# A change to a kernel

A Trainium2 kernel in raw Bass. Each change is traced through the code before it is run; then its result is given, and at the end why.

## The inputs

From the reference program:

~~~python
kernel_name = 'mk_seq_postln_d2_jaxref_r8_15b184'
~~~

The reference program's inputs, by name, type and shape:

~~~text
L0_attn_x: float32 [4, 1024, 128]
L0_attn_Wqkv: float32 [384, 128]
L0_attn_Wout: float32 [128, 128]
L0_ffn_Wg: float32 [8, 128]
L0_ffn_W1: float32 [8, 256, 128]
L0_ffn_W2: float32 [8, 256, 128]
L0_ffn_W3: float32 [8, 128, 256]
L1_attn_w_qkv: float32 [384, 128]
L1_attn_w_out: float32 [128, 128]
L1_attn_b_out: float32 [128]
L1_ffn_rW1: float32 [128, 256]
L1_ffn_rb1: float32 [256]
L1_ffn_rW2: float32 [256, 4]
L1_ffn_rb2: float32 [4]
L1_ffn_We1: float32 [4, 128, 512]
L1_ffn_be1: float32 [4, 512]
L1_ffn_We2: float32 [4, 512, 128]
L1_ffn_be2: float32 [4, 128]
~~~

## The kernel

This version passes the check below. Parts that the changes do not touch are left out, as marked.

~~~python
from contextlib import ExitStack
import numpy as np
import concourse.bass as bass
from concourse import mybir
ALU = mybir.AluOpType
ACT = mybir.ActivationFunctionType
AXX = mybir.AxisListType.X
F32 = mybir.dt.float32
F32R = mybir.dt.float32r
U32 = mybir.dt.uint32
P = 128
B, T, D, H = 4, 1024, 128, 16
DK = D // H
NTOK = B * T
CH = 512
TPC = CH // P
CPB = T // CH
KT = T // P
NT = NTOK // P
HG = 4
G = H // HG
NG = B * G
SLOT = 32
E0, F0 = 8, 256
E1, F1 = 4, 512
NH = E0 * F0 // P
# ... lines 27 to 30 left out
NS = 2
NP = 4
AHEAD = 3
VW = P + SLOT
# ... lines 35 to 38 left out
        for kt in range(KT if not causal else (qc + 1) * TPC):
# ... lines 40 to 44 left out
class Layer:
    def __init__(self, n, sem):
        self.n = n
# ... lines 48 to 67 stand in the diff
        self.v_staged = sem(f"l{n}_v_staged")
        self.scores_ready = sem(f"l{n}_scores_ready")
        self.exp_done = sem(f"l{n}_exp_done")
        self.act_hi = sem(f"l{n}_act_hi")
        self.dve_hi = sem(f"l{n}_dve_hi")
        self.dve_lo = sem(f"l{n}_dve_lo")
        self.pool_lo = sem(f"l{n}_pool_lo")
# ... lines 75 to 78 left out
        self.spare_free = sem(f"l{n}_spare_free")
        self.chain = sem(f"l{n}_chain")
        self.normed = sem(f"l{n}_normed")
# ... lines 82 to 100 stand in the diff
        if s < 0:
            return (i - 1, s + self.S) if prev else None
        if s >= self.S:
            return (i + 1, s - self.S) if nxt else None
        return i, s
class Chain:
    def __init__(self, eng, sem):
        self.eng, self.sem, self.base, self.n = eng, sem, 0, 0
    def at(self, base):
        self.base, self.n = base, 0
    def link(self, ins, apart=None):
        self.n += 1
        ins.then_inc(self.sem, 1)
        self.eng.wait_ge(self.sem, self.base + self.n)
        if apart is not None:
            self.eng.sem_inc(apart, 1)
def build_program(nc, d, out):
    with ExitStack() as ctx:
        def sb(name, shape, dt=F32):
            return ctx.enter_context(nc.sbuf_tensor(name, shape, dt))
        def sem(name):
            return ctx.enter_context(nc.semaphore(name))
        bank = [ctx.enter_context(nc.psum_tensor(f"bank{i}", [P, CH], F32)) for i in range(4)]
        score = [ctx.enter_context(nc.psum_tensor(f"score{i}", [P, 2, CH], F32)) for i in range(NS)]
        hbank = [score[0][:, 0, :], score[0][:, 1, :], score[1][:, 0, :], score[1][:, 1, :]]
        ident = sb("ident", [P, P])
        tri = sb("tri", [P, P])
        expert_row = sb("expert_row", [2 * E0, E0, P], F32R)
        iota8 = sb("iota8", [P, E0])
        w_qkv0 = sb("w_qkv0", [P, 3, P])
        w_qkv1 = sb("w_qkv1", [P, 5, P])
        w_o = [sb(f"w_o{n}", [P, D]) for n in range(2)]
        b_o1 = sb("b_o1", [P, D])
# ... lines 134 to 138 left out
        rb2 = sb("rb2", [P, E1])
        be1 = sb("be1", [P, NH])
        be2 = sb("be2", [2 * E0, D])
        x_tm = sb("x_tm", [P, NT, D])
        v_all = sb("v_all", [P, NT, D])
# ... lines 144 to 158 left out
        with ExitStack() as overlay:
            def osb(name, shape, dt=F32):
                return overlay.enter_context(nc.sbuf_tensor(name, shape, dt))
            k_st = [osb(f"k_st{p}", [P, HG, T], F32R) for p in range(2)]
            q_st = [osb(f"q_st{p}", [P, T], F32R) for p in range(2)]
            v_st = osb("v_st", v_st_shape, F32R)
            probs = [osb(f"probs{p}", [P, 2, CH]) for p in range(NP)]
            p_hi = [osb(f"p_hi{p}", [P, 2, CH], F32R) for p in range(NP)]
            p_lo = [osb(f"p_lo{p}", [P, 2, CH], F32R) for p in range(NP)]
            o_sb = osb("o_sb", [P, CH])
            o_lo = osb("o_lo", [P, TPC, HG, DK])
            o_sum = osb("o_sum", [P, TPC, HG, DK])
            o_rcp = osb("o_rcp", [P, TPC, HG])
            negmax_h = osb("negmax_h", [P, KT, HG, 2])
# ... lines 173 to 178 stand in the diff
            xt = [osb(f"xt{i}", [P, CH]) for i in range(2)]
            xt2 = xt[1]
            x_hi = [osb(f"x_hi{i}", [P, CH], F32R) for i in range(2)]
# ... lines 182 to 207 stand in the diff
        we2_loaded = sem("we2_loaded")
        rows_ready = sem("rows_ready")
        w_upper = sem("w_upper")
        w_lower = sem("w_lower")
# ... lines 212 to 220 stand in the diff
                self.x_turned = sem(f"st{n}_x_turned")
                self.xt_ready = sem(f"st{n}_xt_ready")
                self.qkv_ready = sem(f"st{n}_qkv_ready")
                self.halves_hi = sem(f"st{n}_halves_hi")
                self.halves_lo = sem(f"st{n}_halves_lo")
                self.v_saved = sem(f"st{n}_v_saved")
# ... lines 227 to 233 stand in the diff
                self.o_turned = sem(f"st{n}_o_turned")
                self.ot_ready = sem(f"st{n}_ot_ready")
# ... lines 236 to 269 left out
                    self.xt2_ready = sem("st1_xt2_ready")
                else:
# ... lines 272 to 283 stand in the diff
            return i // G, i % G
        def o_bank(L, qc):
            return bank[qc] if L.causal else bank[0]
        def pe_max_job(pe, L, i, p, m):
            qt, j, half = m // (HG * 2), m // 2 % HG, m % 2
            pe.wait_ge(L.smax_free, i * L.max_jobs + m + 1)
            nc.tensor.matmul(bank[1 + m % 2][:, :], q_st[p][:, qt * P:(qt + 1) * P],
# ... lines 291 to 298 stand in the diff
                                           negmax2[:, half * TPC + t, :], ident[:, :])
            last.then_inc(L.spare_ready, 1)
        def pe_norm(pe, L, chunk, job):
            pe.wait_ge(L.o_saved, chunk + 1)
            pe.wait_ge(L.spare_free, job + 1)
            for t in range(TPC):
                last = nc.tensor.transpose(bank[3][:, t * P:(t + 1) * P], o_sb[:, t * P:(t + 1) * P], ident[:, :])
            last.then_inc(L.spare_ready, 1)
        def pe_scores(pe, L, i, p, s):
            qc, kt, hp, q0, w, _ = L.steps[s]
            pe.wait_ge(L.exp_done, i * L.S + s + 1)
            for a in range(2):
                j = 2 * hp + a
# ... lines 312 to 370 stand in the diff
            with pe.Fori(0, NG // 2 - 1) as u:
# ... lines 372 to 378 stand in the diff
            act.wait_ge(L.pv_done, i * L.S + s + 1)
            nc.scalar.activation(probs[s % NP][:, :, 0:w], score[s % NS][:, :, 0:w], ACT.Exp,
                                 scale=SCALE).then_inc(L.exp_done, 1)
        def wait_probs(eng, L, i, s):
            if L.causal:
                eng.wait_ge(L.clip_done, i * L.S + s + 1)
            else:
                eng.wait_ge(L.exp_done, NS + i * L.S + s + 1)
        def act_hi(act, L, i, s):
            if L.hi_on[s] != "act":
                return
            w = L.steps[s][4]
# ... lines 391 to 402 stand in the diff
                    act_exp(act, L, *ahead)
# ... lines 404 to 418 stand in the diff
                    act_hi(act, L, 0, s)
            act_round(act, L, 0, 0, False, True)
            with act.Fori(0, NG // 2 - 1) as u:
# ... lines 422 to 425 left out
        def dve_clip(dve, L, i, s):
            qc, kt, hp, q0, w, _ = L.steps[s]
# ... lines 428 to 431 left out
            if q0 == kt * P:
                dve_chain[0].link(ins)
                ins = nc.vector.tensor_tensor(e[:, :, 0:P], e[:, :, 0:P],
# ... lines 435 to 450 left out
        def dve_norm(dve, L, job, tile, g):
            c = dve_chain[0]
            turned = bank[3][:, :].rearrange("p (t j c) -> p t j c", t=TPC, j=HG)
            dve.wait_ge(L.spare_ready, job + 1)
            nc.vector.reciprocal(o_rcp[:, :, :], turned[:, :, :, DK])
            c.link(nc.vector.tensor_copy(o_lo[:, :, :, :], turned[:, :, :, LO:LO + DK]))
            c.link(nc.vector.tensor_tensor(o_sum[:, :, :, :], turned[:, :, :, 0:DK], o_lo[:, :, :, :], ALU.add))
            dve.sem_inc(L.spare_free, 1)
            dst = o_tm[:, bass.ds(tile, TPC), bass.ds(g * HG * DK, HG * DK)].rearrange("p t (j c) -> p t j c", c=DK)
            nc.vector.tensor_tensor(dst, o_sum[:, :, :, :],
                                    o_rcp[:, :, :, None].broadcast_to([P, TPC, HG, DK]),
                                    ALU.mult).then_inc(L.normed, 1)
        def dve_max_job(dve, L, i, m):
            qt, j, half = m // (HG * 2), m // 2 % HG, m % 2
# ... lines 465 to 486 stand in the diff
                    nc.vector.tensor_copy(o_sb[:, :], o_bank(L, qc)[:, :]).then_inc(L.o_saved, 1)
                    dve.wait_ge(L.o_saved, CPB * i + qc + 1)
                    dve.sem_inc(L.o_free, 1)
                ahead = L.around(i, s + AHEAD, prev, nxt)
                if ahead:
# ... lines 492 to 516 stand in the diff
                dve_hi(dve, L, 0, s)
                if s < AHEAD - 1:
                    lower_half(dve, nc.vector, L, 0, s, "dve", L.dve_lo)
            dve_round(dve, L, 0, False, True)
            total = c.n
            per = links(L, True, True)
            with dve.Fori(0, NG // 2 - 1) as u:
                for k in range(2):
                    c.at(total + (2 * u + k) * per)
                    dve_round(dve, L, 2 * u + 1 + k, True, True)
                    assert c.n == per
# ... lines 528 to 534 stand in the diff
                "p t (j c) -> p (t j) c", c=DK)
            dst = v_st[:, kt, :].rearrange("p (j c) -> p j c", c=VW)
            nc.gpsimd.tensor_copy(dst[:, :, 0:DK], src).then_inc(v_upper, 1)
            pool.wait_ge(v_upper, L.n * NG * KT + KT * i + kt + 1)
            pool.sem_inc(apart_pool, 1)
            nc.gpsimd.tensor_tensor(dst[:, :, LO:LO + DK], src, dst[:, :, 0:DK].bitcast(F32),
                                    ALU.subtract).then_inc(L.v_staged, 1)
        def pool_round(pool, L, i, prev, nxt):
            for s in range(L.S):
                ahead = L.around(i, s + AHEAD - 1, prev, nxt)
                if ahead:
                    lower_half(pool, nc.gpsimd, L, *ahead, "pool", L.pool_lo)
                if nxt:
                    for kt in range(KT):
                        if L.v_used[kt] == s - 1 or (s == L.S - 1 and L.v_used[kt] == s):
# ... lines 550 to 555 stand in the diff
            pool.wait_ge(fills, FILLS + 2 * L.n + 1)
            nc.gpsimd.memset(v_st[:, :, :].bitcast(F32).rearrange("p t (j c) -> p t j c", c=VW)[:, :, :, DK:DK + 1],
                             1.0).then_inc(fills, 1)
            pool.wait_ge(fills, FILLS + 2 * L.n + 2)
# ... lines 560 to 567 left out
            pool_round(pool, L, NG - 1, True, False)
# ... lines 569 to 622 stand in the diff
        for pl, steps in ((plan[0], (1, 2, 3, 4, 5, 6, 7, 8, 10, 11, None, 12, 13, 14)),
# ... lines 624 to 626 left out
        SPC = NH
        n_exp = [E0, E1]
        def wait_used(eng, signal, count):
# ... lines 630 to 633 left out
        def pe_hidden(pe, st, c, par, n, layer):
# ... lines 635 to 639 left out
            for k in range(2 if layer == 0 else 1):
                for a, (w, x) in enumerate(((w_hi[k], x_hi[par]), (w_lo[k], x_hi[par]), (w_hi[k], x_lo[par]))):
                    last = nc.tensor.matmul(hbank[2 * k + n % 2], w[:, slice_of(n)], x[:, :], start=(a == 0),
# ... lines 643 to 1003 left out
        def pool_end(pool, st, layer):
# ... lines 1005 to 1011 left out
            for c in (2 * B - 2, 2 * B - 1):
                pc.at(2 + 2 * (2 * B - 2) + c - (2 * B - 2))
# ... lines 1014 to 1043 stand in the diff
                sp.dma_start(w_raw[k][:, :], d[name]).then_inc(raw_loaded[k], 16)
            sp.dma_start(rope_a[:, :], d["rope_a"]).then_inc(w_loaded, 16)
            sp.dma_start(rope_b[:, :], d["rope_b"]).then_inc(w_loaded, 16)
            st = stages[1]
            with sp.Fori(0, B) as b:
# ... lines 1049 to 1055 stand in the diff
            sp_attention(sp, layers[1])
            sp.wait_ge(layers[1].normed, CPB * NG)
            sp.dma_start(w_raw[0][:, :], d["we1"]).then_inc(raw_loaded[0], 16)
            sp.dma_start(we2[:, :, :], d["we2"]).then_inc(we2_loaded, 16)
            st = stages[2]
            with sp.Fori(0, 2 * B) as c:
                sp.wait_ge(st.norm2, c + 1)
                sp.dma_start(out_tiles[:, bass.ds(c * TPC, TPC), :], x_out[:, :, :]).then_inc(st.stored, 16)
                sp.wait_ge(st.stored, 16 * (c + 1))
# ... lines 1065 to 1074 stand in the diff
            pool_attention(pool, layers[1])
# ... lines 1076 to 1091 stand in the diff
            act.wait_ge(stages[1].done, 2 * B + 1)
            act_attention(act, layers[1])
            act_end(act, stages[2], 1)
        @block.vector
        def _(dve):
            for L in layers:
                dve.sem_inc(L.exp_done, NS)
                dve.sem_inc(L.pv_done, NP)
                dve.sem_inc(L.o_free, 2 if L.causal else 1)
                dve.sem_inc(L.spare_free, 1)
            dve.sem_inc(layers[1].smax_free, NS)
            for st in stages[1:]:
                dve.sem_inc(st.s_done, NS)
                dve.sem_inc(st.gbc_saved, 1)
# ... lines 1106 to 1127 stand in the diff
            dve_end(dve, stages[1], 0)
            dve.wait_ge(stages[1].done, 2 * B + 1)
            dve_attention(dve, layers[1])
            dve.wait_ge(layers[1].normed, CPB * NG)
# ... lines 1132 to 1147 stand in the diff
            pe.wait_ge(stages[1].done, 2 * B + 1)
            pe_attention(pe, layers[1])
            pe_end(pe, stages[2], 1)
_IN_NAMES = ["x", "ident", "tri", "expert_row", "iota8", "w_qkv0", "w_qkv1", "w_o0", "w_o1", "rope_a",
             "rope_b", "b_o1", "wg", "w1", "w2", "w3", "rw1", "rb1", "rw2", "rb2", "we1", "be1", "we2", "be2"]
def _layout(i):
# ... lines 1154 to 1162 left out
    o["iota8"] = np.tile(np.arange(E0, dtype=f), (P, 1))
# ... lines 1164 to 1172 left out
    o["rope_a"] = c(np.tile(np.concatenate([cos, sin]), (H, 1)))
    o["rope_b"] = c(np.tile(np.concatenate([-sin, cos]), (H, 1)))
# ... lines 1175 to 1201 left out
~~~

## The check

Each version is built for the chip and then run in the instruction-level simulator with its race detector on. The run must end, and the outputs must be finite and agree with the reference within bounds. A version can fail by a data race, a semaphore race, a deadlock, NaN or inf, wrong values, a read of memory that it has not written, or a refusal by the build. The simulator fills memory that was never written with NaN and refuses most reads of bytes that still belong to an earlier tile.

## Change 1, to the kernel above

~~~diff
--- before.py
+++ after.py
@@ -48,20 +48,24 @@
         self.causal = n == 0
         self.steps = steps_of(self.causal)
         self.S = len(self.steps)
+        self.loads = 4 * HG if self.causal else 2 * HG + 2
         assert self.S % NP == 0 and self.S % NS == 0
         self.last = [s for s, x in enumerate(self.steps) if x[5]]
         if self.causal:
-            self.hi_on = ["act"] * self.S
+            self.hi_on = ["dve" if s % 6 == 2 else "act" for s in range(self.S)]
             self.lo_on = ["pool" if s % 2 else "dve" for s in range(self.S)]
         else:
-            self.hi_on = ["dve" if s > 25 and s % 2 else "act" for s in range(self.S)]
-            self.lo_on = ["pool" if s <= 25 and s % 4 else "dve" for s in range(self.S)]
+            self.hi_on = ["act"] * self.S
+            self.lo_on = ["pool" if s % 4 else "dve" for s in range(self.S)]
+        self.whole = [s for s in range(self.S) if s % 4 == 0] if self.causal else []
+        for s in self.whole:
+            self.hi_on[s] = self.lo_on[s] = None
         self.norm_prev, self.norm_0 = 2, self.last[0] + 3
-        self.max_from = 1
-        self.turn = [] if self.causal else [24, 25]
-        self.jobs0 = 1 + len(self.turn)
-        self.jobs = 2 + len(self.turn)
         self.max_jobs = 0 if self.causal else KT * HG * 2
+        self.max_step = 10
+        self.turn_here = None if self.causal else 11
+        self.turn_next = None if self.causal else 27
+        self.jobs = 2 if self.causal else 4
         self.v_used = [max(s for s, x in enumerate(self.steps) if x[1] == kt) for kt in range(KT)]
         self.stacks_loaded = [sem(f"l{n}_stacks_loaded{p}") for p in range(2)]
         self.zeroed = sem(f"l{n}_zeroed")
@@ -82,19 +86,25 @@
         if self.causal:
             self.clip_done = sem(f"l{n}_clip_done")
         else:
-            self.aug_loaded = [sem(f"l{n}_aug_loaded{p}") for p in range(2)]
+            self.aug_loaded = [[sem(f"l{n}_aug_loaded{p}{h}") for h in range(CPB)] for p in range(2)]
             self.smax_ready = sem(f"l{n}_smax_ready")
             self.smax_free = sem(f"l{n}_smax_free")
             self.negmax_ready = sem(f"l{n}_negmax_ready")
-    def spare_base(self, i):
-        return self.jobs0 + len(self.turn) + self.jobs * (i - 1)
-    def max_jobs_at(self, s):
-        if self.causal or s < self.max_from:
-            return range(0)
-        k = s - self.max_from
-        per = self.turn[0] - self.max_from
-        return range(min(self.max_jobs * k // per, self.max_jobs),
-                     min(self.max_jobs * (k + 1) // per, self.max_jobs))
+    def job_norm_prev(self, i):
+        return self.jobs * i - (1 if self.causal else 0)
+    def job_turn_here(self, i):
+        return self.jobs * i + 1
+    def job_norm_0(self, i):
+        return self.jobs * i + (0 if self.causal else 2)
+    def job_turn_next(self, i):
+        return self.jobs * i + 3
+    def max_jobs_at(self, s, nxt):
+        if self.causal:
+            return []
+        first = 2 * (s - self.max_step)
+        if first < 0:
+            return [(0, first + k + 2 * self.S) for k in range(2)]
+        return [(1, first + k) for k in range(2)] if nxt else []
     def count(self, on, who, i, s):
         return i * on.count(who) + on[:s + 1].count(who)
     def around(self, i, s, prev, nxt):
@@ -173,6 +183,8 @@
             negmax = osb("negmax", [P, KT, HG])
             negmax2 = osb("negmax2", [P, KT, 2 * HG])
             negmax_t = osb("negmax_t", [2 * HG, T], F32R)
+            ones_t = osb("ones_t", [HG, T])
+            zeros_t = osb("zeros_t", [HG, T])
         with ExitStack() as overlay:
             xs = [osb(f"xs{i}", [P, TPC, D]) for i in range(2)]
             x_out = osb("x_out", [P, TPC, D])
@@ -182,26 +194,28 @@
             x_lo = [osb(f"x_lo{i}", [P, CH], F32R) for i in range(2)]
             os_ = osb("os_", [P, TPC, D])
             ot = osb("ot", [P, CH])
-            rope_a = osb("rope_a", [P, T])
-            rope_b = osb("rope_b", [P, T])
             gate_bc = [osb(f"gate_bc{i}", [P, CH]) for i in range(2)]
             act_s = [osb(f"act_s{i}", [P, CH]) for i in range(2)]
             lin_u = [osb(f"lin_u{i}", [P, CH]) for i in range(2)]
             hid = [osb(f"hid{i}", [P, CH]) for i in range(2)]
             y_sb = osb("y_sb", [P, CH])
             res = [osb(f"res{i}", [P, TPC, D]) for i in range(2)]
-            rot = [osb(f"rot{i}", [P, CH]) for i in range(4)]
-            qk_hi = [osb(f"qk_hi{i}", [P, CH]) for i in range(2)]
-            qk_lo = [osb(f"qk_lo{i}", [P, CH]) for i in range(2)]
-            rh = osb("rh", [P, 2, CH])
+            qk_hi = [osb(f"qk_hi{i}", [P, CH]) for i in range(4)]
+            qk_lo = [osb(f"qk_lo{i}", [P, CH]) for i in range(4)]
             expert_raw = osb("expert_raw", [2 * E0, E0, P])
             gate_t = osb("gate_t", [2 * E0, CH], F32R)
             w_raw = [osb(f"w_raw{k}", [P, NH * P]) for k in range(2)]
             w_hi = [osb(f"w_hi{k}", [P, NH * P], F32R) for k in range(2)]
             w_lo = [osb(f"w_lo{k}", [P, NH * P], F32R) for k in range(2)]
-            we2 = osb("we2", [P, NH, P])
-        q_scr = [nc.dram_tensor(f"q_scr{n}", [B, 4, P, T], F32, kind="Internal").ap() for n in range(2)]
-        k_scr = [nc.dram_tensor(f"k_scr{n}", [B, 4, P, T], F32, kind="Internal").ap() for n in range(2)]
+            with ExitStack() as layer_only:
+                rope_a = layer_only.enter_context(nc.sbuf_tensor("rope_a", [P, T], F32))
+                rope_b = layer_only.enter_context(nc.sbuf_tensor("rope_b", [P, T], F32))
+                rot = [layer_only.enter_context(nc.sbuf_tensor(f"rot{i}", [P, CH], F32)) for i in range(4)]
+            with ExitStack() as layer_only:
+                rh = layer_only.enter_context(nc.sbuf_tensor("rh", [P, 2, CH], F32))
+                we2 = layer_only.enter_context(nc.sbuf_tensor("we2", [P, NH, P], F32))
+        q_scr = [nc.dram_tensor(f"q_scr{n}", [B, 2 + n, P, T], F32, kind="Internal").ap() for n in range(2)]
+        k_scr = [nc.dram_tensor(f"k_scr{n}", [B, 2 + n, P, T], F32, kind="Internal").ap() for n in range(2)]
         const_loaded = sem("const_loaded")
         w_loaded = sem("w_loaded")
         raw_loaded = [sem(f"raw_loaded{k}") for k in range(2)]
@@ -212,9 +226,10 @@
         fills = sem("fills")
         apart = sem("apart")
         v_upper = sem("v_upper")
-        FILLS = 3
+        FILLS = 1
         apart_pool = sem("apart_pool")
-        ones_stored = sem("ones_stored")
+        first_loaded = sem("first_loaded")
+        ones_loaded = sem("ones_loaded")
         layers = [Layer(n, sem) for n in range(2)]
         class Stage:
             def __init__(self, n):
@@ -227,7 +242,8 @@
                 self.stored = sem(f"st{n}_stored")
                 self.done = sem(f"st{n}_done")
                 if n == 0:
-                    self.x_in = sem("st0_x_in")
+                    self.x_in = [sem(f"st0_x_in{p}") for p in range(2)]
+                    self.pair_stored = [sem(f"st0_pair_stored{p}") for p in range(2)]
                     return
                 self.norm = sem(f"st{n}_norm")
                 self.o_in = sem(f"st{n}_o_in")
@@ -272,12 +288,12 @@
                     self.rh_ready = sem("st2_rh_ready")
         stages = [Stage(n) for n in range(3)]
         block = ctx.enter_context(nc.Block())
-        CONSTS = [(ident, "ident"), (tri, "tri"),
-                  (iota8, "iota8"), (w_qkv0, "w_qkv0"), (w_o[0], "w_o0"), (w_o[1], "w_o1")]
+        FIRST = [(ident, "ident"), (w_qkv0, "w_qkv0")]
+        CONSTS = [(tri, "tri"), (iota8, "iota8"), (w_o[0], "w_o0"), (w_o[1], "w_o1"), (expert_raw, "expert_row")]
         WEIGHTS = [(w_qkv1, "w_qkv1"), (wg, "wg"), (w3, "w3"), (rw1, "rw1"), (rb1, "rb1"), (rw2, "rw2"),
                    (be1, "be1"), (be2, "be2")]
-        ALL_CONSTS = 16 * (len(CONSTS) + 2)
-        ALL_W = 16 * (len(WEIGHTS) + 4)
+        ALL_CONSTS = 16 * len(CONSTS)
+        ALL_W = 16 * (len(WEIGHTS) + 5)
         x_tiles = d["x"].rearrange("(t p) c -> p t c", p=P)
         out_tiles = out.rearrange("(t p) c -> p t c", p=P)
         def bg(i):
@@ -291,8 +307,7 @@
                              k_st[p][:, j, half * CH:(half + 1) * CH],
                              start=True, stop=True).then_inc(L.smax_ready, 1)
         def pe_turn(pe, L, i, half, job):
-            if half == 0:
-                pe.wait_ge(L.negmax_ready, i + 1)
+            pe.wait_ge(L.negmax_ready, CPB * i + half + 1)
             pe.wait_ge(L.spare_free, job + 1)
             for t in range(TPC):
                 last = nc.tensor.transpose(bank[3][0:2 * HG, t * P:(t + 1) * P],
@@ -312,59 +327,65 @@
                 last = nc.tensor.matmul(score[s % NS][:, a, 0:w], k_st[p][:, j, kt * P:(kt + 1) * P],
                                         q_st[p][:, q0:q0 + w], start=True, stop=True)
             last.then_inc(L.scores_ready, 1)
-        def pe_loaded(pe, L, i, p):
-            if L.causal:
-                pe.wait_ge(L.stacks_loaded[p], 16 * 2 * HG * (i // 2 + 1))
-            else:
-                pe.wait_ge(L.aug_loaded[p], 16 * 2 * (i // 2 + 1))
+        def pe_loaded(pe, L, i, p, s):
+            if L.causal and s == 0:
+                pe.wait_ge(L.stacks_loaded[p], 16 * L.loads * (i // 2 + 1))
+            if not L.causal and s in (0, L.S // CPB):
+                pe.wait_ge(L.aug_loaded[p][s // (L.S // CPB)], 16 * 2 * (i // 2 + 1))
         def pe_values(pe, L, i, s):
             qc, kt, hp, q0, w, last_step = L.steps[s]
-            if L.hi_on[s] == "act":
-                pe.wait_ge(L.act_hi, L.count(L.hi_on, "act", i, s))
-            lo = L.dve_lo if L.lo_on[s] == "dve" else L.pool_lo
-            pe.wait_ge(lo, L.count(L.lo_on, L.lo_on[s], i, s))
+            if s in L.whole:
+                wait_probs(pe, L, i, s)
+            else:
+                if L.hi_on[s] == "act":
+                    pe.wait_ge(L.act_hi, L.count(L.hi_on, "act", i, s))
+                lo = L.dve_lo if L.lo_on[s] == "dve" else L.pool_lo
+                pe.wait_ge(lo, L.count(L.lo_on, L.lo_on[s], i, s))
             if hp == 0 and L.steps.index([x for x in L.steps if x[1] == kt][0]) == s:
                 pe.wait_ge(L.v_staged, KT * i + kt + 1)
             if kt == 0 and hp == 0:
                 pe.wait_ge(L.o_free, CPB * i + qc + 1)
             for a in range(2):
                 j = 2 * hp + a
-                for k, half in enumerate((p_hi, p_lo)):
+                v = v_st[:, kt, j * P:(j + 1) * P]
+                parts = [(v.bitcast(F32), probs)] if s in L.whole else [(v, p_hi), (v, p_lo)]
+                for k, (v, part) in enumerate(parts):
                     last = nc.tensor.matmul(o_bank(L, qc)[:, q0 - qc * CH:q0 - qc * CH + w],
-                                            v_st[:, kt, j * P:(j + 1) * P], half[s % NP][:, a, 0:w],
+                                            v, part[s % NP][:, a, 0:w],
                                             start=(kt == 0 and j == 0 and k == 0),
-                                            stop=(last_step and a == 1 and k == 1))
+                                            stop=(last_step and a == 1 and part is parts[-1][1]))
             last.then_inc(L.pv_done, 1)
         def pe_round(pe, L, i, p, prev, nxt):
-            base = L.spare_base(i) if prev else len(L.turn)
-            n0 = 1 if prev else 0
             for s in range(L.S):
                 ahead = L.around(i, s + AHEAD, prev, nxt)
                 if ahead:
-                    if ahead[1] == 0:
-                        pe_loaded(pe, L, ahead[0], 1 - p)
-                    pe_scores(pe, L, ahead[0], p if s + AHEAD < L.S else 1 - p, ahead[1])
+                    ap = p if s + AHEAD < L.S else 1 - p
+                    pe_loaded(pe, L, ahead[0], ap, ahead[1])
+                    pe_scores(pe, L, ahead[0], ap, ahead[1])
+                jobs = L.max_jobs_at(s, nxt)
+                for k, m in jobs[:1]:
+                    if m == 0:
+                        pe.wait_ge(L.stacks_loaded[1 - p], 16 * L.loads * ((i + 1) // 2 + 1))
+                    pe_max_job(pe, L, i + k, (1 - p) if k else p, m)
                 pe_values(pe, L, i, s)
-                if nxt:
-                    if s == L.max_from and not L.causal:
-                        pe.wait_ge(L.stacks_loaded[1 - p], 16 * 2 * HG * ((i + 1) // 2 + 1))
-                    for m in L.max_jobs_at(s):
-                        pe_max_job(pe, L, i + 1, 1 - p, m)
+                for k, m in jobs[1:]:
+                    pe_max_job(pe, L, i + k, (1 - p) if k else p, m)
                 if prev and s == L.norm_prev:
-                    pe_norm(pe, L, CPB * i - 1, base)
+                    pe_norm(pe, L, CPB * i - 1, L.job_norm_prev(i))
+                if s == L.turn_here:
+                    pe_turn(pe, L, i, 1, L.job_turn_here(i))
                 if s == L.norm_0:
-                    pe_norm(pe, L, CPB * i, base + n0)
-                if nxt and s in L.turn:
-                    h = L.turn.index(s)
-                    pe_turn(pe, L, i + 1, h, base + n0 + 1 + h)
+                    pe_norm(pe, L, CPB * i, L.job_norm_0(i))
+                if nxt and s == L.turn_next:
+                    pe_turn(pe, L, i + 1, 0, L.job_turn_next(i))
         def pe_attention(pe, L):
-            pe.wait_ge(L.stacks_loaded[0], 16 * 2 * HG)
+            pe.wait_ge(L.stacks_loaded[0], 16 * L.loads)
             if not L.causal:
-                for m in range(L.max_jobs):
+                pe.wait_ge(ones_loaded, 16 * 2 * HG)
+                for m in range(first_max_jobs(L)):
                     pe_max_job(pe, L, 0, 0, m)
-                for h in range(2):
-                    pe_turn(pe, L, 0, h, h)
-            pe_loaded(pe, L, 0, 0)
+                pe_turn(pe, L, 0, 0, 0)
+            pe_loaded(pe, L, 0, 0, 0)
             for s in range(AHEAD):
                 pe_scores(pe, L, 0, 0, s)
             pe_round(pe, L, 0, 0, False, True)
@@ -372,7 +393,9 @@
                 pe_round(pe, L, 2 * u + 1, 1, True, True)
                 pe_round(pe, L, 2 * u + 2, 0, True, True)
             pe_round(pe, L, NG - 1, 1, True, False)
-            pe_norm(pe, L, CPB * NG - 1, L.spare_base(NG - 1) + 2)
+            pe_norm(pe, L, CPB * NG - 1, L.job_norm_prev(NG))
+        def first_max_jobs(L):
+            return 2 * (L.S - L.max_step)
         def act_exp(act, L, i, s):
             w = L.steps[s][4]
             act.wait_ge(L.scores_ready, i * L.S + s + 1)
@@ -391,12 +414,13 @@
             wait_probs(act, L, i, s)
             nc.scalar.activation(p_hi[s % NP][:, :, 0:w], probs[s % NP][:, :, 0:w],
                                  ACT.Copy).then_inc(L.act_hi, 1)
-        def act_turn(act, L, half, job):
+        def act_turn(act, L, i, p, half, job):
+            if not isinstance(i, int) or i > 0:
+                act.wait_ge(L.aug_loaded[1 - p][half], 32 * ((i - 1) // 2 + 1))
             act.wait_ge(L.spare_ready, job + 1)
             nc.scalar.activation(negmax_t[:, half * CH:(half + 1) * CH], bank[3][0:2 * HG, :],
                                  ACT.Copy).then_inc(L.spare_free, 1)
         def act_round(act, L, i, p, prev, nxt):
-            base = (L.spare_base(i) + 2) if prev else len(L.turn) + 1
             for s in range(L.S):
                 ahead = L.around(i, s + AHEAD, prev, nxt)
                 if ahead:
@@ -404,15 +428,13 @@
                 ahead = L.around(i, s + AHEAD - (1 if L.causal else 0), prev, nxt)
                 if ahead:
                     act_hi(act, L, *ahead)
-                if nxt and s in L.turn:
-                    h = L.turn.index(s)
-                    if h == 0:
-                        act.wait_ge(L.aug_loaded[p], 32 * (i // 2 + 1))
-                    act_turn(act, L, h, base + h)
+                if s == L.turn_here:
+                    act_turn(act, L, i, p, 1, L.job_turn_here(i))
+                if nxt and s == L.turn_next:
+                    act_turn(act, L, i + 1, 1 - p, 0, L.job_turn_next(i))
         def act_attention(act, L):
             if not L.causal:
-                act_turn(act, L, 0, 0)
-                act_turn(act, L, 1, 1)
+                act_turn(act, L, 0, 0, 0, 0)
             for s in range(AHEAD):
                 act_exp(act, L, 0, s)
                 if not L.causal or s < AHEAD - 1:
@@ -465,22 +487,26 @@
             dve.wait_ge(L.smax_ready, i * L.max_jobs + m + 1)
             nc.vector.tensor_reduce(negmax_h[:, qt, j, half:half + 1], bank[1 + m % 2][:, :], AXX, ALU.max,
                                     negate=True).then_inc(L.smax_free, 1)
-        def dve_negmax(dve, L, i):
-            dve.wait_ge(L.smax_free, NS + (i + 1) * L.max_jobs)
+        def dve_negmax(dve, L, i, half):
+            q = slice(half * TPC, (half + 1) * TPC)
+            dve.wait_ge(L.smax_free, NS + i * L.max_jobs + (half + 1) * (L.max_jobs // CPB))
             c = dve_chain[0]
-            c.link(nc.vector.tensor_tensor(negmax[:, :, :], negmax_h[:, :, :, 0], negmax_h[:, :, :, 1], ALU.min))
-            c.link(nc.vector.tensor_copy(negmax2[:, :, 0:HG].bitcast(F32R), negmax[:, :, :]))
-            nc.vector.tensor_tensor(negmax2[:, :, HG:2 * HG].bitcast(F32R), negmax[:, :, :],
-                                    negmax2[:, :, 0:HG], ALU.subtract).then_inc(L.negmax_ready, 1)
+            c.link(nc.vector.tensor_tensor(negmax[:, q, :], negmax_h[:, q, :, 0], negmax_h[:, q, :, 1], ALU.min))
+            c.link(nc.vector.tensor_copy(negmax2[:, q, 0:HG].bitcast(F32R), negmax[:, q, :]))
+            nc.vector.tensor_tensor(negmax2[:, q, HG:2 * HG].bitcast(F32R), negmax[:, q, :],
+                                    negmax2[:, q, 0:HG], ALU.subtract).then_inc(L.negmax_ready, 1)
+        def dve_max_step(dve, L, i, jobs):
+            for k, m in jobs:
+                dve_max_job(dve, L, i + k, m)
+                if (m + 1) % (L.max_jobs // CPB) == 0:
+                    dve_negmax(dve, L, i + k, (m + 1) // (L.max_jobs // CPB) - 1)
         def clips(L, steps):
             return sum(L.causal and L.steps[s][3] == L.steps[s][1] * P for s in steps)
         def links(L, prev, nxt):
-            n = 2 * (1 + prev) + (2 if nxt and not L.causal else 0)
+            n = 2 * (1 + prev) + (0 if L.causal else 2 * (1 + nxt))
             return n + clips(L, range(0 if nxt else AHEAD, L.S))
         def dve_round(dve, L, i, prev, nxt):
             b, g = bg(i)
-            base = L.spare_base(i) if prev else len(L.turn)
-            n0 = 1 if prev else 0
             for s, (qc, kt, hp, q0, w, last_step) in enumerate(L.steps):
                 if last_step:
                     dve.wait_ge(L.pv_done, NP + i * L.S + s + 1)
@@ -492,25 +518,20 @@
                     if L.causal:
                         dve_clip(dve, L, *ahead)
                     dve_hi(dve, L, *ahead)
+                dve_max_step(dve, L, i, L.max_jobs_at(s, nxt)[:1])
                 ahead = L.around(i, s + AHEAD - 1, prev, nxt)
                 if ahead:
                     lower_half(dve, nc.vector, L, *ahead, "dve", L.dve_lo)
-                if nxt:
-                    for m in L.max_jobs_at(s):
-                        dve_max_job(dve, L, i + 1, m)
-                        if m == L.max_jobs - 1:
-                            dve_negmax(dve, L, i + 1)
+                dve_max_step(dve, L, i, L.max_jobs_at(s, nxt)[1:])
                 if prev and s == L.norm_prev:
                     pb, pg = bg(i - 1)
-                    dve_norm(dve, L, base, pb * KT + TPC, pg)
+                    dve_norm(dve, L, L.job_norm_prev(i), pb * KT + TPC, pg)
                 if s == L.norm_0:
-                    dve_norm(dve, L, base + n0, b * KT, g)
+                    dve_norm(dve, L, L.job_norm_0(i), b * KT, g)
         def dve_attention(dve, L):
             c = dve_chain[0] = Chain(dve, L.chain)
             if not L.causal:
-                for m in range(L.max_jobs):
-                    dve_max_job(dve, L, 0, m)
-                dve_negmax(dve, L, 0)
+                dve_max_step(dve, L, 0, [(0, m) for m in range(first_max_jobs(L))])
             for s in range(AHEAD):
                 if L.causal:
                     dve_clip(dve, L, 0, s)
@@ -528,7 +549,7 @@
             total += (NG - 2) * per
             c.at(total)
             dve_round(dve, L, NG - 1, True, False)
-            dve_norm(dve, L, L.spare_base(NG - 1) + 2, (B - 1) * KT + TPC, G - 1)
+            dve_norm(dve, L, L.job_norm_prev(NG), (B - 1) * KT + TPC, G - 1)
         def pool_stage_v(pool, L, i, kt):
             b, g = bg(i)
             src = v_all[:, bass.ds(b * KT + kt, 1), bass.ds(g * HG * DK, HG * DK)].rearrange(
@@ -550,6 +571,11 @@
                             pool.wait_ge(L.pv_done, NP + i * L.S + L.v_used[kt] + 1)
                             pool_stage_v(pool, L, i + 1, kt)
         def pool_attention(pool, L):
+            if not L.causal:
+                nc.gpsimd.memset(ones_t[:, :], 1.0)
+                nc.gpsimd.memset(zeros_t[:, :], 0.0)
+                for p in range(2):
+                    nc.gpsimd.memset(q_st[p][:, :].bitcast(F32), 0.0)
             for p in range(2):
                 nc.gpsimd.memset(k_st[p][:, :, :].bitcast(F32), 0.0).then_inc(L.zeroed, 1)
             nc.gpsimd.memset(v_st[:, :, :].bitcast(F32), 0.0).then_inc(fills, 1)
@@ -569,54 +595,89 @@
         def sp_load_stacks(sp, L, i, p):
             b, g = bg(i)
             for j in range(HG):
-                r = slice(SLOT * j, SLOT * (j + 1))
-                for scr, dst in ((k_scr, k_st[p][r, j, :]), (q_scr, q_st[p][r, :])):
-                    src = scr[L.n][bass.ds(b, 1), :, bass.ds(g * HG * DK + j * DK, DK), :]
-                    sp.dma_start(dst.bitcast(F32),
-                                 src.rearrange("b t c n -> (b t) c n")).then_inc(L.stacks_loaded[p], 16)
-        def sp_load_aug(sp, L, i, p):
-            sp.wait_ge(L.spare_free, 1 + (len(L.turn) if isinstance(i, int) and i == 0
-                                          else L.spare_base(i)))
+                def halves(scr, first, n):
+                    return scr[L.n][bass.ds(b, 1), first:first + n, bass.ds(g * HG * DK + j * DK, DK), :].rearrange(
+                        "b t c n -> (b t) c n")
+                r = SLOT * j
+                if L.causal:
+                    for t in range(2):
+                        rt = slice(r + 2 * DK * t, r + 2 * DK * (t + 1))
+                        sp.dma_start(k_st[p][rt, j, :].bitcast(F32), halves(k_scr, 0, 2)).then_inc(L.stacks_loaded[p], 16)
+                        sp.dma_start(q_st[p][rt, :].bitcast(F32),
+                                     halves(q_scr, t, 1).broadcast_to([2, DK, T])).then_inc(L.stacks_loaded[p], 16)
+                else:
+                    rt = slice(r, r + 3 * DK)
+                    sp.dma_start(k_st[p][rt, j, :].bitcast(F32), halves(k_scr, 0, 3)).then_inc(L.stacks_loaded[p], 16)
+                    sp.dma_start(q_st[p][rt, :].bitcast(F32), halves(q_scr, 0, 3)).then_inc(L.stacks_loaded[p], 16)
+            if not L.causal:
+                for k in range(2):
+                    sp.dma_start(aug_rows(p, k), zeros_t[:, :]).then_inc(L.stacks_loaded[p], 16)
+        def aug_rows(p, k):
+            r = 3 * DK + k
+            return q_st[p][r:r + SLOT * (HG - 1) + 1:SLOT, :].bitcast(F32)
+        def sp_load_aug(sp, L, i, p, half):
+            job = L.job_turn_here(i) if half else L.job_turn_next(i - 1)
+            sp.wait_ge(L.spare_free, 1 + job + 1)
+            q = slice(half * CH, (half + 1) * CH)
             for k in range(2):
-                r = 3 * DK + k
-                sp.dma_start(q_st[p][r:r + SLOT * (HG - 1) + 1:SLOT, :].bitcast(F32),
-                             negmax_t[k * HG:(k + 1) * HG, :].bitcast(F32)).then_inc(L.aug_loaded[p], 16)
+                sp.dma_start(aug_rows(p, k)[:, q],
+                             negmax_t[k * HG:(k + 1) * HG, q].bitcast(F32)).then_inc(L.aug_loaded[p][half], 16)
         def sp_attention(sp, L):
-            sp.wait_ge(L.zeroed, 1)
-            sp_load_stacks(sp, L, 0, 0)
-            sp.wait_ge(L.zeroed, 2)
-            sp_load_stacks(sp, L, 1, 1)
-            if not L.causal:
-                sp_load_aug(sp, L, 0, 0)
-            if not L.causal:
-                sp_load_aug(sp, L, 1, 1)
+            for p in range(2):
+                sp.wait_ge(L.zeroed, p + 1)
+                if not L.causal:
+                    for j in range(HG):
+                        r = SLOT * j + 3 * DK
+                        sp.dma_start(k_st[p][r:r + 2, j, :].bitcast(F32), ones_t[0:2, :]).then_inc(ones_loaded, 16)
+                sp_load_stacks(sp, L, p, p)
+            if L.causal:
+                for t, name in WEIGHTS:
+                    sp.dma_start(t[tuple(slice(None) for _ in t.shape)], d[name]).then_inc(w_loaded, 16)
+                sp.dma_start(x_tm[:, :, :], x_tiles).then_inc(w_loaded, 16)
+                sp.dma_start(b_o1[:, :], d["b_o1"].broadcast_to([P, D])).then_inc(w_loaded, 16)
+                sp.dma_start(rb2[:, :], d["rb2"].broadcast_to([P, E1])).then_inc(w_loaded, 16)
+            else:
+                sp_load_aug(sp, L, 0, 0, 0)
+                sp_load_aug(sp, L, 0, 0, 1)
+                sp_load_aug(sp, L, 1, 1, 0)
             with sp.Fori(0, NG // 2 - 1) as u:
                 for k in range(2):
                     i = 2 * u + 2 + k
                     sp.wait_ge(L.scores_ready, (i - 1) * L.S)
                     sp_load_stacks(sp, L, i, k)
                     if not L.causal:
-                        sp_load_aug(sp, L, i, k)
+                        sp_load_aug(sp, L, i - 1, 1 - k, 1)
+                        sp_load_aug(sp, L, i, k, 0)
+            if not L.causal:
+                sp_load_aug(sp, L, NG - 1, 1, 1)
         def pe_turn_tiles(dst, src):
             for t in range(TPC):
                 last = nc.tensor.transpose(dst[:, t * P:(t + 1) * P], src[:, t, :], ident[:, :])
             return last
-        def pe_qkv(st, w, x):
+        def pe_qkv(st, w, x, par):
             for a in range(2):
-                nc.tensor.matmul(hbank[a], w[:, a, :], x[:, :], start=True, stop=True)
+                nc.tensor.matmul(hbank[2 * par + a], w[:, a, :], x[:, :], start=True, stop=True)
             for t in range(TPC):
-                last = nc.tensor.matmul(bank[0][:, t * P:(t + 1) * P], x[:, t * P:(t + 1) * P], w[:, 2, :],
+                last = nc.tensor.matmul(bank[par][:, t * P:(t + 1) * P], x[:, t * P:(t + 1) * P], w[:, 2, :],
                                         start=True, stop=True)
             last.then_inc(st.qkv_ready, 1)
         def sp_store_halves(sp, st, n, c, b, hh):
             sp.wait_ge(st.halves_lo, 2 * (c + 1))
             sp.wait_ge(st.halves_hi, 2 * (c + 1))
-            for a, scr, order in ((0, q_scr, "hhll" if n == 0 else "hhl"), (1, k_scr, "hlhl" if n == 0 else "hlh")):
+            for a, scr, order in ((0, q_scr, "hhl"), (1, k_scr, "hlh")):
                 for t, what in enumerate(order):
                     src = qk_hi[a] if what == "h" else qk_lo[a]
                     dst = scr[n][bass.ds(b, 1), t, :, hh * CH:(hh + 1) * CH].rearrange("b c n -> (b c) n")
                     sp.dma_start(dst, src[:, :]).then_inc(st.stored, 16)
-        STORES = [8 * 16, 6 * 16]
+        STORES = 6 * 16
+        def sp_store_pair(sp, st, c, b, hh):
+            sp.wait_ge(st.halves_lo, 2 * (c + 1))
+            sp.wait_ge(st.halves_hi, 2 * (c + 1))
+            for a, scr in ((0, q_scr), (1, k_scr)):
+                for t, half in enumerate((qk_hi, qk_lo)):
+                    dst = scr[0][bass.ds(b, 1), t, :, hh * CH:(hh + 1) * CH].rearrange("b c n -> (b c) n")
+                    sp.dma_start(dst, half[2 * hh + a][:, :]).then_inc(st.pair_stored[hh], 16)
+        PAIR = 4 * 16
         class Beside:
             pass
         plan = [Beside(), Beside()]
@@ -1014,30 +1075,27 @@
                 pool_back(pool, pc, st, c, layer)
         @block.sync
         def _(sp):
+            def load_x(c):
+                sp.dma_start(xs[c % 2][:, :, :], x_tiles[:, bass.ds(c * TPC, TPC), :]).then_inc(st.x_in[c % 2], 16)
+            st = stages[0]
+            for t, name in FIRST:
+                sp.dma_start(t[tuple(slice(None) for _ in t.shape)], d[name]).then_inc(first_loaded, 16)
+            load_x(0)
+            load_x(1)
             for t, name in CONSTS:
                 sp.dma_start(t[tuple(slice(None) for _ in t.shape)], d[name]).then_inc(const_loaded, 16)
-            sp.dma_start(expert_raw[:, :, :], d["expert_row"]).then_inc(const_loaded, 16)
-            sp.dma_start(x_tm[:, :, :], x_tiles).then_inc(const_loaded, 16)
-            for t, name in WEIGHTS:
-                sp.dma_start(t[tuple(slice(None) for _ in t.shape)], d[name]).then_inc(w_loaded, 16)
-            sp.dma_start(b_o1[:, :], d["b_o1"].broadcast_to([P, D])).then_inc(w_loaded, 16)
-            sp.dma_start(rb2[:, :], d["rb2"].broadcast_to([P, E1])).then_inc(w_loaded, 16)
-            sp.wait_ge(fills, FILLS)
-            for b in range(B):
-                for hh in range(2):
-                    sp.dma_start(k_scr[1][b, 3, :, hh * CH:(hh + 1) * CH],
-                                 gate_bc[0][:, :]).then_inc(ones_stored, 16)
-                    sp.dma_start(q_scr[1][b, 3, :, hh * CH:(hh + 1) * CH],
-                                 gate_bc[1][:, :]).then_inc(ones_stored, 16)
-            sp.wait_ge(ones_stored, 16 * 4 * B)
-            st = stages[0]
-            with sp.Fori(0, B) as b:
+            with sp.Fori(0, B - 1) as b:
                 for hh in range(2):
                     c = 2 * b + hh
+                    sp_store_pair(sp, st, c, b, hh)
                     sp.wait_ge(st.x_turned, c + 1)
-                    sp.dma_start(xs[0][:, :, :], x_tiles[:, bass.ds(c * TPC, TPC), :]).then_inc(st.x_in, 16)
-                    sp_store_halves(sp, st, 0, c, b, hh)
-            sp.wait_ge(st.stored, STORES[0] * 2 * B)
+                    sp.dma_start(xs[hh][:, :, :],
+                                 x_tiles[:, bass.ds((c + 2) * TPC, TPC), :]).then_inc(st.x_in[hh], 16)
+            for hh in range(2):
+                sp_store_pair(sp, st, 2 * (B - 1) + hh, B - 1, hh)
+            for hh in range(2):
+                sp.wait_ge(st.pair_stored[hh], PAIR * (B + 1))
+            sp.sem_inc(st.done, 1)
             sp_attention(sp, layers[0])
             sp.wait_ge(layers[0].normed, CPB * NG)
             for k, name in enumerate(("w1", "w2")):
@@ -1049,7 +1107,7 @@
                 for hh in range(2):
                     c = 2 * b + hh
                     sp_store_halves(sp, st, 1, c, b, hh)
-                    sp.wait_ge(st.stored, STORES[1] * (c + 1))
+                    sp.wait_ge(st.stored, STORES * (c + 1))
                     sp.wait_ge(st.v_saved, c + 1)
                     sp.wait_ge(st.x_kept, c + 1)
                     sp.sem_inc(st.done, 1)
@@ -1065,10 +1123,10 @@
                 sp.sem_inc(st.done, 1)
         @block.gpsimd
         def _(pool):
-            nc.gpsimd.memset(gate_bc[0][:, :], 1.0).then_inc(fills, 1)
-            nc.gpsimd.memset(gate_bc[1][:, :], 0.0).then_inc(fills, 1)
             nc.gpsimd.memset(mhalf[:, :], -0.5).then_inc(fills, 1)
-            pool.wait_ge(stages[0].done, 2 * B + 1)
+            pool.wait_ge(rows_ready, 1)
+            pool.wait_ge(stages[0].done, 1)
+            pool.wait_ge(stages[0].v_saved, 2 * B + 2)
             pool_attention(pool, layers[0])
             pool_end(pool, stages[1], 0)
             pool.wait_ge(stages[1].done, 2 * B + 1)
@@ -1076,16 +1134,21 @@
             pool_end(pool, stages[2], 1)
         @block.scalar
         def _(act):
+            st = stages[0]
+            with act.Fori(0, B) as u:
+                for par in range(2):
+                    c = 2 * u + par
+                    act.wait_ge(st.x_turned, c + 1)
+                    nc.scalar.activation(xt[par][:, :], bank[3 - par][:, :], ACT.Copy).then_inc(st.xt_ready, 1)
+                    act.wait_ge(st.qkv_ready, c + 1)
+                    act.wait_ge(st.pair_stored[par], PAIR * (u + 1))
+                    for a in range(2):
+                        nc.scalar.activation(qk_hi[2 * par + a][:, :].bitcast(F32R), hbank[2 * par + a],
+                                             ACT.Copy).then_inc(st.halves_hi, 1)
             act.wait_ge(const_loaded, ALL_CONSTS)
             nc.scalar.activation(expert_row[:, :, :], expert_raw[:, :, :], ACT.Copy).then_inc(rows_ready, 1)
-            st = stages[0]
-            with act.Fori(0, 2 * B) as c:
-                act.wait_ge(st.x_turned, c + 2)
-                nc.scalar.activation(xt[0][:, :], bank[3][:, :], ACT.Copy).then_inc(st.xt_ready, 1)
-                act.wait_ge(st.qkv_ready, c + 1)
-                act.wait_ge(st.done, c + 1)
-                for a in range(2):
-                    nc.scalar.activation(qk_hi[a][:, :].bitcast(F32R), hbank[a], ACT.Copy).then_inc(st.halves_hi, 1)
+            act.wait_ge(rows_ready, 1)
+            act.wait_ge(stages[0].done, 1)
             act_attention(act, layers[0])
             act.wait_ge(w_loaded, ALL_W)
             act_end(act, stages[1], 0)
@@ -1106,22 +1169,24 @@
                 dve.sem_inc(st.y_saved, 1)
                 dve.sem_inc(st.done, 1)
             dve.sem_inc(stages[1].u_done, NS)
-            dve.sem_inc(stages[0].x_turned, 1)
-            dve.sem_inc(stages[0].done, 1)
-            dve.wait_ge(const_loaded, ALL_CONSTS)
+            for par in range(2):
+                dve.sem_inc(stages[0].pair_stored[par], PAIR)
+            dve.sem_inc(stages[0].v_saved, 2)
             dve.wait_ge(fills, FILLS)
             st = stages[0]
-            with dve.Fori(0, 2 * B) as c:
-                dve.wait_ge(st.qkv_ready, c + 1)
-                for a in range(2):
-                    dve.wait_ge(st.halves_hi, 2 * c + a + 1)
-                    nc.vector.tensor_tensor(qk_lo[a][:, :].bitcast(F32R), hbank[a], qk_hi[a][:, :],
-                                            ALU.subtract).then_inc(st.halves_lo, 1)
-                nc.vector.tensor_copy(v_all[:, bass.ds(c * TPC, TPC), :],
-                                      bank[0][:, :].rearrange("p (t c) -> p t c", c=D)).then_inc(st.v_saved, 1)
-                dve.wait_ge(st.stored, STORES[0] * (c + 1))
-                dve.wait_ge(st.v_saved, c + 1)
-                dve.sem_inc(st.done, 1)
+            with dve.Fori(0, B) as u:
+                for par in range(2):
+                    c = 2 * u + par
+                    dve.wait_ge(st.qkv_ready, c + 1)
+                    for a in range(2):
+                        dve.wait_ge(st.halves_hi, 2 * c + a + 1)
+                        nc.vector.tensor_tensor(qk_lo[2 * par + a][:, :].bitcast(F32R), hbank[2 * par + a],
+                                                qk_hi[2 * par + a][:, :], ALU.subtract).then_inc(st.halves_lo, 1)
+                    nc.vector.tensor_copy(v_all[:, bass.ds(c * TPC, TPC), :],
+                                          bank[par][:, :].rearrange("p (t c) -> p t c", c=D)).then_inc(st.v_saved, 1)
+            dve.wait_ge(const_loaded, ALL_CONSTS)
+            dve.wait_ge(rows_ready, 1)
+            dve.wait_ge(stages[0].done, 1)
             dve_attention(dve, layers[0])
             dve.wait_ge(w_loaded, ALL_W)
             dve.wait_ge(layers[0].normed, CPB * NG)
@@ -1132,16 +1197,18 @@
             dve_end(dve, stages[2], 1)
         @block.tensor
         def _(pe):
+            pe.wait_ge(first_loaded, 16 * len(FIRST))
+            st = stages[0]
+            with pe.Fori(0, B) as u:
+                for par in range(2):
+                    c = 2 * u + par
+                    pe.wait_ge(st.x_in[par], 16 * (u + 1))
+                    pe_turn_tiles(bank[3 - par], xs[par]).then_inc(st.x_turned, 1)
+                    pe.wait_ge(st.xt_ready, c + 1)
+                    pe.wait_ge(st.v_saved, c + 1)
+                    pe_qkv(st, w_qkv0, xt[par], par)
+            pe.wait_ge(st.v_saved, 2 * B + 2)
             pe.wait_ge(const_loaded, ALL_CONSTS)
-            pe.wait_ge(fills, FILLS)
-            st = stages[0]
-            with pe.Fori(0, 2 * B) as c:
-                pe.wait_ge(st.x_in, 16 * (c + 1))
-                pe_turn_tiles(bank[3], xs[0]).then_inc(st.x_turned, 1)
-                pe.wait_ge(st.xt_ready, c + 1)
-                pe.wait_ge(st.done, c + 1)
-                pe_qkv(st, w_qkv0, xt[0])
-            pe.wait_ge(st.v_saved, 2 * B)
             pe_attention(pe, layers[0])
             pe.wait_ge(w_loaded, ALL_W)
             pe_end(pe, stages[1], 0)
~~~

### Trace

1. Hunks in order.
- Layer tables: adds `loads`, `whole`, `max_step`=10, `turn_here`=11, `turn_next`=27, `jobs`=4 (layer 1) or 2 (layer 0).
- Semaphores and numbering: `aug_loaded[p][half]`; `job_*` functions replace `spare_base`; new `max_jobs_at`.
- Buffers: `ones_t`, `zeros_t`, four `qk_hi`/`qk_lo`; `rope_*`/`rot` share space with `rh`/`we2`; scratch gets 2 or 3 slabs.
- Signals: `first_loaded`, `ones_loaded`, `x_in[2]`, `pair_stored[2]`, `FILLS`=1, `ALL_CONSTS`, `ALL_W`.
- PE attention: `pe_turn`, `pe_loaded`, `pe_values`, `pe_round`; banks 0 to 3 and `score`.
- ACT: `act_turn` and its places. DVE: negmax by halves, `dve_max_step`, `links`. Pool: extra memsets.
- SP: stacks, zeros, augmentation rows by half, weights moved into layer 0's attention.
- Stage 0: two-parity pipeline on the SP, ACT, DVE and PE queues.

2. Stage 0 first trips. SP fills `xs[0]` and `xs[1]`. PE at c=0 turns into `bank[3]`, then writes `hbank[0..1]` and `bank[0]`. At c=1 it uses `bank[2]`, `hbank[2..3]` and `bank[1]`. At c=2 the wait on `v_saved` for 3 against a seed of 2 means c=0 has been saved. DVE's copy comes after both subtractions, which waited for `halves_hi`, so the hbank readers are done. `xt[0]` is rewritten after ACT has already passed `qkv_ready` 1.

3. Can `qk_hi[0]` be overwritten while being stored? At u=1 ACT waits for `pair_stored[0]` 128: a seed of 64 plus four stores of 16. DVE's `qk_lo` follows `halves_hi`, hence that wait. The reload of `xs[hh]` follows `x_turned`. The last reload is c+2=2(B-2)+1+2=7, the last tile. SP then waits for 64*5 on each parity and raises `done`. ACT, DVE and Pool wait for it, and for `rows_ready`, which covers `expert_raw`. PE waits for `v_saved` 10, all eight saves.

4. Counts and space. `w_loaded` gets 8 weights, `x_tm`, `b_o1`, `rb2`, `rope_a`, `rope_b`: 13, equal to `len(WEIGHTS) + 5`. Attention grows by 8 KiB to about 124 KiB per partition. The stage overlay is about 130 KiB against about 134 before, so the larger of the two shrinks.

5. Layer 0. With `jobs`=2, `norm_prev` is job 2i-1 and `norm_0` is 2i. Jobs 0 to 2NG-2 come before the final job 2NG-1, so the numbering has no gap. Whole steps read `probs` after `wait_probs`, and `act_exp` reuses the slot only after `pv_done`. Causal `q_st` rows are all loaded: two blocks of 16 in each slot of 32. The inside of `dve_hi` and `lower_half` is left out.

6. Layer 1 max jobs. `first_max_jobs` is 2*(32-10)=44. At s=0 jobs 44 and 45 of i run, at s=9 jobs 62 and 63; from s=10 jobs 0 to 43 of i+1. Half 0 ends at s=25, before the turn at 27; half 1 ends at s=9, before the turn at 11. Chain links are 4 for the norms and 4 for two negmax halves in a middle round, as `links` says. The constant rows of `k_st` are written by `ones_loaded` and PE waits for all 128.

7. Does each augmentation load wait for its turn? The wait is `sp.wait_ge(L.spare_free, 1 + job + 1)`: seed plus jobs 0 to job.
- (i=1, half 0): `job_turn_next(0)`=3, wait 5. Seed 1 and jobs 0,1,2,3 give 5. Correct.
- (i=0, half 1): `job_turn_here(0)`=1, wait 3. Correct.
- (i=0, half 0): `job_turn_next(-1)` = 4*(-1)+3 = -1, wait 1+(-1)+1 = 1. The actual turn is `pe_turn(pe, L, 0, 0, 0)`, job 0, whose release brings `spare_free` to 2.

The seed `dve.sem_inc(L.spare_free, 1)` at kernel start already meets 1, so this wait holds nothing.

8. Following that load. SP issues the stacks for p=0 and p=1, then at once the two DMAs from `negmax_t[k * HG:(k + 1) * HG, q]` into `aug_rows(0, k)[:, q]`. Does any other wait order them? Between them and the stack loads there is only `zeroed`, passed earlier. So the DMA reads `negmax_t[:, 0:512]` with no order against ACT's `act_turn(act, L, 0, 0, 0, 0)`, which writes it after 44 max jobs and a transpose.
The destination also races: the `zeros_t` DMAs into the same rows (`stacks_loaded[0]`) were issued earlier on the same queue with no completion wait. The Trainium skill's DMA page says two DMAs on one engine are not ordered and that only the full completion semaphore orders them. PE's first max jobs read `q_st[0]` half 0 as well, without waiting for `aug_loaded[0][0]`.

9. Would the read be of unwritten memory instead? Summing the attention tiles puts `negmax_t` near 112 to 116 KiB in the overlay, over the end of `w_lo[1]` and the start of `rope_a`, which layer 0's end used. `rope_a` is certainly loaded and `w_lo` is presumably written there, so stale finite bytes are likelier than NaN.

10. The end of layer 1. Final `pe_norm` uses `job_norm_prev(NG)` = 64 and waits for `spare_free` 65. Jobs done: 1 in the preamble, 3 in round 0, 4 in each of 14 middle rounds, and 3 in round 15, where `if nxt and s == L.turn_next` skips the turn. That is 63, plus the seed: 64. PE waits for ever, and DVE waits for `spare_ready` 65. The same numbering explains both faults: job 0 stands in for a missing -1, and job 63 never occurs.

11. Remaining places. `act_turn` for i>0 waits for the previous load of that half before rewriting `negmax_t`; `negmax2` is rewritten only after later `smax_ready` signals from PE, behind the turn. `ones_t` and `zeros_t` memsets precede the `zeroed` memsets on Pool; each core handles its share in order.

12. Weighing. Two faults are certain: an ungated augmentation load at the start of layer 1's attention, and a hang at its final norm. The unordered accesses to `negmax_t` and `q_st[0]` come first in the run by sixteen rounds, and the detector is on. The forecast is a data race, with the hang as the alternative should the race go unreported.

Verdict before the run: it fails with a data race (chance of passing: 2 in 100).

### Result

The version failed with a data race.

~~~text
RaceCondition: Single-core race (core 0)
WRITE(q_st0) without proper synchronization with prior op READ(q_st0) which is PE instruction #3574, but this WRITE is only synchronized with PE instructions through #3568. The current op is SDMA packets on HWDGE queue of SP (qSPDynamicHW) engines 0,1,2,3 (#394 on engine 0).
Prior Instruction I-10518 :  PE Matmult wait:S[l1_smax_free]>=6 out=[dt.float32@bank2_set:[[512, 128], [1, 512]]] in=[dt.float32r@k_st0_set+2560:[[4096, 128], [1, 512]], dt.float32r@q_st0_set:[[1024, 128], [1, 128]]] start_tensor_calc=True stop_tensor_calc=True tile_size=(128, 128) tile_position=(0, 0)  update:S[l1_smax_ready]++1
Current Instruction I-454 :  SP DMACopy wait:S[l1_spare_free]>=1 out=[dt.float32@q_st0_set+24576:[[32768, 4], [1, 512]]] in=[dt.float32@negmax_t_set:[[1024, 4], [1, 512]]] queue=qSPDynamicHW mode=Copy oob_is_err=True cce_op=AluOpType.bypass single_packet=False ant_dge_precooked=False  update:S[l1_aug_loaded00]+=16
~~~

## Trying a fix

Steps 7 and 8 name it: I-454 is the `aug_rows(0, 0)` load with `l1_spare_free>=1`, and PE #3574 (I-10518) is max job 5, reading `q_st0`. Job 0 needs a wait for 2. Step 10's final norm needs job 63, on PE and DVE alike.

~~~diff
--- before.py
+++ after.py
@@ -394,5 +394,5 @@
                 pe_round(pe, L, 2 * u + 2, 0, True, True)
             pe_round(pe, L, NG - 1, 1, True, False)
-            pe_norm(pe, L, CPB * NG - 1, L.job_norm_prev(NG))
+            pe_norm(pe, L, CPB * NG - 1, L.jobs * NG - 1)
         def first_max_jobs(L):
             return 2 * (L.S - L.max_step)
@@ -550,5 +550,5 @@
             c.at(total)
             dve_round(dve, L, NG - 1, True, False)
-            dve_norm(dve, L, L.job_norm_prev(NG), (B - 1) * KT + TPC, G - 1)
+            dve_norm(dve, L, L.jobs * NG - 1, (B - 1) * KT + TPC, G - 1)
         def pool_stage_v(pool, L, i, kt):
             b, g = bg(i)
@@ -617,5 +617,6 @@
             return q_st[p][r:r + SLOT * (HG - 1) + 1:SLOT, :].bitcast(F32)
         def sp_load_aug(sp, L, i, p, half):
-            job = L.job_turn_here(i) if half else L.job_turn_next(i - 1)
+            first = isinstance(i, int) and i == 0
+            job = L.job_turn_here(i) if half else (0 if first else L.job_turn_next(i - 1))
             sp.wait_ge(L.spare_free, 1 + job + 1)
             q = slice(half * CH, (half + 1) * CH)
~~~

The first load now waits for 2, hence for ACT's turn of job 0, which follows PE's transposes and so the max jobs and the stack loads they waited for. The last norm becomes job 63 in layer 1 and stays 31 in layer 0; 63 releases plus the seed meet PE's wait for 64. No space changes. The remaining risk is the rest of layer 1 and stage 2, which the race kept from running and whose code is partly left out. Chance of passing: 86 in 100.

The patched version passed the check.

The pass confirms that, with all three hunks, the run ends and the detector reports no race; the patched version was not run on a chip. It cures the fault: the first load now follows the turn that produces its data, and the loads by half remain. It gives up only a start that was too early. No run tested the hunks apart, so the hang at the last norm was never seen. The forecast's open risk, the rest of layer 1 and stage 2, ran clean.

## Why change 1 failed

The deciding rule comes from the code: a wait on `spare_free` for the release of job n must count the seed and jobs 0 to n, so n + 2. Before the change, `sp_load_aug` treated `i == 0` apart and waited for 1 + `len(L.turn)`, which is 3: the seed and both preamble turns.

A chip could be harmed, because the code sets no order between the load and the turn or the max jobs: stale `negmax_t` bytes can enter `q_st[0]`, and the max jobs can read them where zeros belong.

The trace in hindsight. The forecast of a data race was right. Step 7 decides the race and holds. Step 10's count holds by the code, though no run shows its hang. Step 8 lists the consequences of step 7.

Step 8 puts `negmax_t` and the `zeros_t` loads first and the PE read last. The message names the PE read; the other two pairs follow from the code, but no message reports them. Step 9 rests on "presumably" for `w_lo`; the result shows only that the race was met first.

To carry over. When a change derives wait counts from a per-round job formula, evaluate it at the first and last index by hand. With a seed of 1, a job number of −1 turns the wait into one that the seed already meets, and a job number one past the last job makes a wait that is never met.
